# A change to a kernel

A Trainium2 kernel in raw Bass. Each change is traced through the code before it is run; then its result is given, and at the end why.

## The inputs

From the reference program:

~~~python
kernel_name = 'mk_xattn_seq_d2_seqx_r8_2ecdf2'
~~~

The reference program's inputs, by name, type and shape:

~~~text
x: float32 [64, 128, 128]
ctx_1024: float32 [64, 77, 128]
mask_Bx1xSxS2_ff0: float32 [64, 1, 128, 77]
mask_1x1xSxS2_ff0: float32 [1, 1, 128, 77]
mask_1xSxS2_bk1: bool [1, 128, 77]
L0_xattn_ln1_w: float32 [128]
L0_xattn_ln2_w: float32 [128]
L0_xattn_Wq: float32 [128, 1024]
L0_xattn_Wk: float32 [128, 256]
L0_xattn_Wv: float32 [128, 256]
L0_xattn_Wo: float32 [1024, 128]
L0_xattn_Wgate: float32 [128, 512]
L0_xattn_Wup: float32 [128, 512]
L0_xattn_Wdown: float32 [512, 128]
L1_xattn_position_encoding: float32 [1, 512, 128]
L1_xattn_content_bias: float32 [16, 64]
L1_xattn_position_bias: float32 [16, 64]
L1_xattn_segment_encoding: float32 [2, 16, 64]
L1_xattn_segment_bias: float32 [16, 64]
L1_xattn_Wq: float32 [128, 16, 64]
L1_xattn_Wk: float32 [128, 16, 64]
L1_xattn_Wv: float32 [128, 16, 64]
L1_xattn_Wr: float32 [128, 16, 64]
L1_xattn_Wo: float32 [128, 16, 64]
L1_xattn_ln1_gamma: float32 [128]
L1_xattn_ln1_beta: float32 [128]
L1_xattn_W1: float32 [128, 512]
L1_xattn_b1: float32 [512]
L1_xattn_W2: float32 [512, 128]
L1_xattn_b2: float32 [128]
L1_xattn_ln2_gamma: float32 [128]
L1_xattn_ln2_beta: float32 [128]
~~~

## The kernel

This version passes the check below. Parts that the changes do not touch are left out, as marked.

~~~python
from contextlib import ExitStack
import concourse.bass as bass
from concourse import mybir
F32 = mybir.dt.float32
U8 = mybir.dt.uint8
ALU = mybir.AluOpType
ACT = mybir.ActivationFunctionType
AX = mybir.AxisListType
B, S, C, H = 64, 128, 77, 128
NH, D = 16, 64
CC = NH // 2
GKV = 4
# ... lines 13 to 23 left out
def at_least(eng, sem, value):
    if isinstance(value, int) and value <= 0:
        return
    eng.wait_ge(sem, value)
# ... lines 28 to 34 left out
        sp.nop(nofuse=True)
def by_pairs(eng, first, end, step):
    with eng.Fori(first // 2, end // 2) as half:
        for k in range(2):
            step(2 * half + (first % 2 + k), (first + k) % 2)
def bcast_mid(ap, n):
    return ap.unsqueeze(1).to_broadcast([ap.shape[0], n, ap.shape[1]])
def bcast_last(ap, n):
    return ap.unsqueeze(2).to_broadcast([ap.shape[0], ap.shape[1], n])
def layer0(nc, d, x1T, ident, ps, halfneg):
    with ExitStack() as ctx:
# ... lines 46 to 101 left out
        s_ready, s_masked, s_max, s_centred, p_ready = (sem(n) for n in ("s_ready", "s_masked", "s_max", "s_centred", "p_ready"))
        pt_ready, pt_out, pt_out_v = sem("pt_ready"), sem("pt_out"), sem("pt_out_v")
        pv_ready, sum_inv, a_ready = sem("pv_ready"), sem("sum_inv"), sem("a_ready")
        at_ready, at_out, wo_ready, xp_ready = sem("at_ready"), sem("at_out"), sem("wo_ready"), sem("xp_ready")
        sq2_ready, mean2_ready, rstd2_ready, hn_ready = (sem(n) for n in ("sq2_ready", "mean2_ready", "rstd2_ready", "hn_ready"))
        hnt_ready, hnt_out, gate_ready, up_ready = (sem(n) for n in ("hnt_ready", "hnt_out", "gate_ready", "up_ready"))
        tanh_ready, silu_ready, ht_ready = sem("tanh_ready"), sem("silu_ready"), sem("ht_ready")
        down_ready, x1t_out = sem("down_ready"), sem("x1t_out")
        NW = 8
        block = ctx.enter_context(nc.Block())
        @block.sync
        def _(sp):
            def load(b, p):
                dma_after(sp, rope_s_ready, b - 1)
                dma_after(sp, q_ready, b - 1)
                dma_after(sp, kv_ready, b - 1)
                dma_after(sp, s_masked, 2 * (b - 1))
                sp.dma_start(XC[p][:, 0, :], d["x"][b, :, :]).then_inc(x_in[p], 16)
                sp.dma_start(XC[p][0:C, 1, :], d["ctx"][b, :, :]).then_inc(x_in[p], 16)
                sp.dma_start(XT[p][:, :], d["xT"][b, :, :]).then_inc(x_in[p], 16)
                sp.dma_start(CT[p][:, :], d["ctxT"][:, b, :]).then_inc(x_in[p], 16)
                sp.dma_start(MK[p][:, :], d["mask"][b, :, :]).then_inc(x_in[p], 16)
            def load_residual(b, p):
                dma_after(sp, xp_ready, b - 1)
                sp.dma_start(XR[p][:, :], d["x"][b, :, :]).then_inc(xr_in[p], 16)
            sp.wait_ge(pads, 1)
            load(0, 0)
            for t, n in ((wq, "wq0"), (wkv, "wkv0"), (wgu, "wgu"), (lns, "lns")):
                sp.dma_start(t[:, :], d[n]).then_inc(w_in, 16)
            sp.dma_start(rope_q[:, :], d["rope"][:, 0, :]).then_inc(w_in, 16)
            sp.dma_start(rope_k[:, :], d["rope"][0:C, 1, :]).then_inc(w_in, 16)
            sp.dma_start(wo[:, :, :], d["wo0"]).then_inc(w_in, 16)
            sp.dma_start(wd[:, :, :], d["wd"]).then_inc(w_in, 16)
            load(1, 1)
            load_residual(0, 0)
            load_residual(1, 1)
            def both(b, p):
                load(b, p)
                load_residual(b, p)
            by_pairs(sp, 2, B, both)
        @block.tensor
# ... lines 143 to 149 stand in the diff
            def project_kv(f, p):
                at_least(pe, xp_ready, f - 1)
                nc.tensor.matmul(ps[0:C, 2, :], CT[p][:, :], wkv[:, :], start=True, stop=True).then_inc(kv_ready, 1)
            def transpose_probs(m):
                at_least(pe, at_out, 2 * m)
                at_least(pe, a_ready, 3 * m)
                at_least(pe, s_masked, 2 * (m + 1))
                pe.wait_ge(p_ready, 2 * (m + 1))
                for g, bank in enumerate((3, 4, 5, 7)):
                    for n in range(4 * g, 4 * g + 4):
                        mm = nc.tensor.transpose(ps[0:C, bank, (n % 4) * S:(n % 4 + 1) * S], P[:, n, :], ident[:, :])
                    mm.then_inc(pt_ready, 1)
            def transpose_normed(e):
                pe.wait_ge(hn_ready, e + 1)
                nc.tensor.transpose(ps[:, 6, 0:S], HN[:, :], ident[:, :]).then_inc(hnt_ready, 1)
            def gate_up(e):
                pe.wait_ge(hnt_out, e + 1)
                for k in range(FC):
                    mm = nc.tensor.matmul(ps[:, 6, k * S:(k + 1) * S], wgu[:, k * 128:(k + 1) * 128], HNT[:, :],
                                          start=True, stop=True)
                mm.then_inc(gate_ready, 1)
                at_least(pe, pt_out_v, upto_last(e + 2))
                for k in range(FC):
                    mm = nc.tensor.matmul(ps[:, 7, k * S:(k + 1) * S], wgu[:, FF + k * 128:FF + (k + 1) * 128], HNT[:, :],
                                          start=True, stop=True)
                mm.then_inc(up_ready, 1)
            def weigh_values(m, p):
                pe.wait_ge(pt_out, 3 * (m + 1))
                pe.wait_ge(pt_out_v, m + 1)
                for k, (a, z) in enumerate(BANKS):
                    for n in range(a, z):
                        g = n // 4
                        mm = nc.tensor.matmul(ps[:, 3 + k, (n - a) * VW:(n - a + 1) * VW], PT[:, n, :], VA[p][:, g, :],
                                              start=True, stop=True)
                mm.then_inc(pv_ready, 1)
            def transpose_k(f):
                pe.wait_ge(kv_out, f + 1)
# ... lines 187 to 190 left out
            def transpose_q(f, k):
                if k == 0:
                    at_least(pe, silu_ready, f - 1)
                    if isinstance(f, int) and f < 2:
                        at_least(pe, s_masked, 2 * f)
                        at_least(pe, pt_out_v, f)
                    pe.wait_ge(q_roped, f + 1)
                else:
                    at_least(pe, ht_ready, f - 1)
                for c in range(4 * k, 4 * k + 4):
                    mm = nc.tensor.transpose(ps[:, 6 + k, (c % 4) * S:(c % 4 + 1) * S],
                                             QA[:, 2 * c:2 * c + 2, :].rearrange("q u d -> q (u d)"), ident[:, :])
                mm.then_inc(qt_ready, 1)
            def scores(f):
                pe.wait_ge(kt_out, f + 1)
                pe.wait_ge(q_parts, f + 1)
                at_least(pe, x1t_out, f - 1)
                for k in range(2):
                    pe.wait_ge(qt_out, 2 * f + k + 1)
                    for i in range(4):
                        for u in range(2):
                            mm = nc.tensor.matmul(ps[:, S_BANKS[2 * k + u], i * C:(i + 1) * C], QT[64 * u:64 * u + 64, 4 * k + i, :],
                                                  KT[64 * u:64 * u + 64, k, :], start=True, stop=True)
                    mm.then_inc(s_ready, 1)
            def transpose_attn(m):
                pe.wait_ge(a_ready, 3 * (m + 1))
                for k in range(2):
                    for c in range(4 * k, 4 * k + 4):
                        mm = nc.tensor.transpose(ps[:, 3 + k, (c % 4) * S:(c % 4 + 1) * S],
                                                 A[:, c * 128:(c + 1) * 128], ident[:, :])
                    mm.then_inc(at_ready, 1)
            def down(e):
                pe.wait_ge(ht_ready, e + 1)
                at_least(pe, q_parts, upto_last(e + 3))
                at_least(pe, s_masked, 2 * upto_last(e + 2))
                for k in range(FC):
                    nc.tensor.matmul(ps[:, 0, 0:S], wd[:, k, :], HT[:, k, :], start=(k == 0), stop=False)
                nc.tensor.matmul(ps[:, 0, 0:S], XP[:, :], ident[:, :], start=False, stop=True).then_inc(down_ready, 1)
            def project_out(m):
                pe.wait_ge(at_out, 2 * (m + 1))
# ... lines 231 to 239 stand in the diff
                if mid:
                    transpose_probs(t)
                if end:
                    gate_up(t - 1)
                if mid:
                    weigh_values(t, p)
                if front:
                    transpose_k(t + 1)
                    transpose_q(t + 1, 0)
                if end:
                    down(t - 1)
                if front:
                    transpose_q(t + 1, 1)
# ... lines 253 to 267 stand in the diff
        def _(act):
            def kv_evict(f, p):
                act.wait_ge(rstd_ready, f + 1)
                act.wait_ge(kv_ready, f + 1)
                at_least(act, k_parts, f)
                at_least(act, pv_ready, f - 1)
                nc.scalar.activation(KS[:, :], ps[0:C, 2, 0:GKV * D], ACT.Copy, scale=rstd[p][0:C, 1:2])
                nc.scalar.activation(VA[p][:, :, 0:D], ps[0:C, 2, GKV * D:].rearrange("c (g d) -> c g d", g=GKV),
                                     ACT.Copy, scale=rstd[p][0:C, 1:2]).then_inc(kv_out, 1)
            def probs_evict(m):
                for g, bank in enumerate((3, 4, 5)):
                    act.wait_ge(pt_ready, 4 * m + g + 1)
                    if g == 0:
                        at_least(act, pv_ready, m)
                    nc.scalar.copy(PT[:, 4 * g:4 * g + 4, :], ps[0:C, bank, :].rearrange("c (n q) -> c n q", n=4)).then_inc(pt_out, 1)
            def normed_evict(e):
                act.wait_ge(hnt_ready, e + 1)
                at_least(act, up_ready, e)
                nc.scalar.copy(HNT[:, :], ps[:, 6, 0:S]).then_inc(hnt_out, 1)
            def tanh(e):
                act.wait_ge(gate_ready, e + 1)
                at_least(act, silu_ready, e)
                nc.scalar.activation(TH[:, :], ps[:, 6, :], ACT.Tanh, scale=0.5).then_inc(tanh_ready, 1)
            def k_evict(f):
                at_least(act, s_ready, 2 * f)
                act.wait_ge(kt_ready, f + 1)
                nc.scalar.copy(KT[:, :, :], ps[:, 2, 0:2 * C].rearrange("p (a c) -> p a c", a=2)).then_inc(kt_out, 1)
            def q_evict(f, k):
                act.wait_ge(qt_ready, 2 * f + k + 1)
                nc.scalar.copy(QT[:, 4 * k:4 * k + 4, :], ps[:, 6 + k, :].rearrange("c (n q) -> c n q", n=4)).then_inc(qt_out, 1)
            def exps(f):
                for k in range(2):
                    act.wait_ge(s_centred, 2 * f + k + 1)
                    nc.scalar.activation(P[:, 8 * k:8 * k + 8, :], P[:, 8 * k:8 * k + 8, :], ACT.Exp).then_inc(p_ready, 1)
            def attn_evict(m):
                at_least(act, wo_ready, m)
                for k in range(2):
                    act.wait_ge(at_ready, 2 * m + k + 1)
# ... lines 306 to 309 left out
            def step(t, p, front=True, mid=True, end=True):
                if front:
                    kv_evict(t + 1, 1 - p)
                if end:
                    normed_evict(t - 1)
                if mid:
                    probs_evict(t)
                if end:
                    tanh(t - 1)
                if front:
                    k_evict(t + 1)
                    q_evict(t + 1, 0)
                if end:
                    x1_evict(t - 1)
                if front:
                    q_evict(t + 1, 1)
                if mid:
                    attn_evict(t)
                if front:
                    exps(t + 1)
            act.wait_ge(pads, 2)
            step(-1, 1, mid=False, end=False)
            step(0, 0, end=False)
            step(1, 1)
            step(2, 0)
            by_pairs(act, 3, B - 1, step)
            step(B - 1, 1, front=False)
            step(B, 0, front=False, mid=False)
        @block.vector
        def _(dve):
            def mean_squares(f, p):
# ... lines 341 to 344 left out
                nc.vector.tensor_reduce(ss[:, :], sq[:, :, :], AX.X, ALU.add).then_inc(summed, 1)
                dve.wait_ge(summed, f + 1)
                at_least(dve, rstd_ready, f)
                nc.vector.tensor_scalar(ms[:, :], ss[:, :], 1.0 / H, EPS0, ALU.mult, ALU.add).then_inc(mean_ready, 1)
# ... lines 349 to 352 left out
            def rope(f):
# ... lines 354 to 358 left out
                nc.vector.tensor_tensor(QA[:, :, :], q, bcast_mid(rope_s[:, 0:D], NH), ALU.mult)
                nc.vector.tensor_tensor(QB[:, :, 0:D // 2], q[:, :, D // 2:], bcast_mid(rope_s[:, D:D + D // 2], NH), ALU.mult)
                nc.vector.tensor_tensor(QB[:, :, D // 2:], q[:, :, 0:D // 2], bcast_mid(rope_s[:, D + D // 2:], NH),
# ... lines 362 to 366 left out
            def silu(e):
                dve.wait_ge(tanh_ready, e + 1)
                at_least(dve, ht_ready, e)
                nc.vector.scalar_tensor_tensor(SG[:, :], TH[:, :], 1.0, ps[:, 6, :], ALU.add, ALU.mult).then_inc(silu_ready, 1)
# ... lines 371 to 386 left out
            def mask_max(f, p):
                at_least(dve, pt_ready, 4 * f)
                at_least(dve, s_centred, 2 * f)
                for k in range(2):
                    dve.wait_ge(s_ready, 2 * f + k + 1)
# ... lines 392 to 394 left out
                    nc.vector.tensor_tensor(P[:, 8 * k:8 * k + 8, :].rearrange("p (k n) c -> p k n c", k=2), sc, mk,
                                            ALU.add).then_inc(s_masked, 1)
                for k in range(2):
                    dve.wait_ge(s_masked, 2 * f + k + 1)
                    nc.vector.tensor_reduce(MX[:, 8 * k:8 * k + 8], P[:, 8 * k:8 * k + 8, :], AX.X, ALU.max).then_inc(s_max, 1)
            def residual_norm(m, p):
# ... lines 401 to 403 left out
                nc.vector.tensor_tensor(XP[:, :], ps[:, 2, 0:H], XR[p][:, :], ALU.add).then_inc(xp_ready, 1)
# ... lines 405 to 407 left out
                nc.vector.tensor_reduce(ss2[:, :], sq2[:, :], AX.X, ALU.add).then_inc(sq2_ready, 1)
                dve.wait_ge(sq2_ready, 2 * m + 2)
                nc.vector.tensor_scalar(ms2[:, :], ss2[:, :], 1.0 / H, EPS0, ALU.mult, ALU.add).then_inc(mean2_ready, 1)
# ... lines 411 to 413 left out
            def step(t, p, front=True, mid=True, end=True, more=True):
                if front:
                    rope(t + 1)
                if mid:
                    probs_evict(t)
                if end:
                    silu(t - 1)
                if mid:
                    normalise(t)
                if front:
                    mask_max(t + 1, 1 - p)
                    if more:
                        mean_squares(t + 2, p)
                if mid:
                    residual_norm(t, p)
                if front and more:
                    scaled_rope(t + 2, p)
# ... lines 431 to 445 left out
            step(-1, 1, mid=False, end=False)
            step(0, 0, end=False)
            step(1, 1)
            step(2, 0)
            by_pairs(dve, 3, B - 3, step)
            step(B - 3, 1)
            step(B - 2, 0, more=False)
            step(B - 1, 1, front=False)
            step(B, 0, front=False, mid=False)
        @block.gpsimd
        def _(pool):
# ... lines 457 to 460 left out
            def rope_sum(f):
                pool.wait_ge(q_parts, f + 1)
                nc.gpsimd.tensor_tensor(QA[:, :, :], QA[:, :, :], QB[:, :, :], ALU.add).then_inc(q_roped, 1)
            def rope_keys(f):
# ... lines 465 to 471 left out
                nc.gpsimd.tensor_tensor(ka, k, bcast_mid(rope_k[:, 0:D], GKV), ALU.mult)
                nc.gpsimd.tensor_tensor(kb[:, :, 0:h], k[:, :, h:], bcast_mid(rope_k[:, D:D + h], GKV), ALU.mult)
                nc.gpsimd.tensor_tensor(kb[:, :, h:], k[:, :, 0:h], bcast_mid(rope_k[:, D + h:], GKV), ALU.mult).then_inc(k_parts, 1)
                pool.wait_ge(k_parts, f + 1)
                nc.gpsimd.tensor_tensor(KA[:, :], KA[:, :], KB[:, :], ALU.add).then_inc(k_roped, 1)
            def centre(f):
                for k in range(2):
                    pool.wait_ge(s_max, 2 * f + k + 1)
                    nc.gpsimd.tensor_tensor(P[:, 8 * k:8 * k + 8, :], P[:, 8 * k:8 * k + 8, :],
                                            bcast_last(MX[:, 8 * k:8 * k + 8], C), ALU.subtract).then_inc(s_centred, 1)
# ... lines 482 to 485 left out
            def step(t, p, front=True, mid=True, more=True):
                if front:
                    rope_keys(t + 1)
                    rope_sum(t + 1)
                    centre(t + 1)
                    if more:
                        rstd_x(t + 2, p)
                if mid:
                    rstd_mlp(t)
# ... lines 495 to 500 left out
            by_pairs(pool, 3, B - 3, step)
            step(B - 3, 1)
            step(B - 2, 0, more=False)
            step(B - 1, 1, front=False)
def prepare1(nc, d, t, ident, ones, ps):
    MT, GM, WT, U, DW, DC, ctxT = t["MT"], t["GM"], t["WT"], t["U"], t["DW"], t["DC"], t["ctxT"]
    with ExitStack() as ctx:
# ... lines 508 to 598 left out
        def _(dve):
# ... lines 600 to 605 left out
            for c in range(CC):
                dve.wait_ge(r_ready, c + 1)
                nc.vector.tensor_scalar(rS[:, c, :], ps[:, c, 0:J], se0[:, c:c + 1], None, ALU.add).then_inc(rs_out, 1)
# ... lines 609 to 635 left out
            nc.vector.tensor_tensor(WT[:, :, :], WT[:, :, :], bcast_last(bc[:, :], J), ALU.add).then_inc(consts, 1)
# ... lines 637 to 643 left out
def position_terms(nc, t, bd, x1T, ps):
    GM, WT, U = t["GM"], t["WT"], t["U"]
    with ExitStack() as ctx:
# ... lines 647 to 655 left out
        def loop(eng, step):
            step(0, 0)
            step(1, 1)
            by_pairs(eng, 2, S // 2, step)
        @block.scalar
        def _(act):
            def step(k, p):
                at_least(act, g_ready, 3 * (k - 1))
                nc.scalar.copy(xq[p][:, :, :], x1T[:, :, bass.ds(2 * k, 2)].rearrange("p b s -> p s b")).then_inc(xq_ready, 1)
# ... lines 665 to 667 left out
            def step(k, p):
                pe.wait_ge(xq_ready, k + 1)
                at_least(pe, w_added, 3 * (k - 1))
                for g, (a, z) in enumerate(BANKS):
                    nc.tensor.matmul(ps[:, 3 * p + g, 0:(z - a) * CW1], xq[p][:, :, :].rearrange("p s b -> p (s b)"),
                                     GM[:, a:z, bass.ds(S - 2 - 2 * k, CW1)], start=True, stop=True).then_inc(g_ready, 1)
            loop(pe, step)
        @block.vector
        def _(dve):
            def step(k, p):
                at_least(dve, stored[p], 16 * (k - p))
                for g, (a, z) in enumerate(BANKS):
                    dve.wait_ge(g_ready, 3 * k + g + 1)
                    nc.vector.tensor_tensor(ev[p][:, a:z, :], ps[:, 3 * p + g, 0:(z - a) * CW1].rearrange("p (n c) -> p n c", c=CW1),
                                            WT[:, a:z, bass.ds(S - 2 - 2 * k, CW1)], ALU.add).then_inc(w_added, 1)
            loop(dve, step)
        @block.gpsimd
        def _(pool):
            def step(k, p):
                pool.wait_ge(w_added, 3 * k + 3)
                nc.gpsimd.tensor_tensor(ev[p][:, :, :], ev[p][:, :, :], U[:, :, :], ALU.add).then_inc(u_added, 1)
# ... lines 689 to 691 left out
            def step(k, p):
                dma_after(sp, u_added, k + 1)
                for s in range(2):
                    sp.dma_start(bd[:, 2 * k + s, :], ev[p][64 * s:64 * s + 64, :, :].rearrange("b n c -> b (n c)")).then_inc(stored[p], 16)
# ... lines 696 to 698 left out
def layer1(nc, d, t, bd, out, x1T, ident, ps, halfneg):
    MT, DW, DC, ctxT = t["MT"], t["DW"], t["DC"], t["ctxT"]
    with ExitStack() as ctx:
        def sb(name, shape, dt=F32):
            return ctx.enter_context(nc.sbuf_tensor("l1_" + name, shape, dt))
        def sem(name):
            return ctx.enter_context(nc.semaphore("l1_" + name))
        wv = sb("wv", [128, NH * D])
        wo = sb("wo", [128, CC, H])
        w1 = sb("w1", [128, FF])
        w2 = sb("w2", [128, FC, H])
        b1 = sb("b1", [128, FC])
        rows = sb("rows", [128, 5, H])
        seg8 = sb("seg8", [128, C], U8)
        seg = sb("seg", [128, C])
        nm = sb("nm", [128, C])
        XT = [sb(f"XT{p}", [128, S]) for p in range(2)]
        CT = [sb(f"CT{p}", [128, C]) for p in range(2)]
        BD = [sb(f"BD{p}", [128, NH, CW1]) for p in range(2)]
        DS = sb("DS", [128, NH])
        T = sb("T", [128, NH, C])
        Z = sb("Z", [128, NH, 2, C])
        X1 = [sb(f"X1{p}", [128, H]) for p in range(2)]
        VA = [sb(f"VA{p}", [C, NH, VW]) for p in range(2)]
        P = sb("P", [128, NH, C])
        MX = sb("MX", [128, NH])
        PT = sb("PT", [C, NH, S])
        RS = sb("RS", [128, NH])
        A = sb("A", [128, NH * D])
        AT = sb("AT", [128, CC, S])
        Y = sb("Y", [128, 2, H])
        st = sb("st", [128, 2, 6])
        mv = sb("mv", [128, 2, 2])
        ve = sb("ve", [128, 2])
        rs = sb("rs", [128, 2])
        NRM = sb("NRM", [128, 2, H])
        Z1 = sb("Z1", [128, H])
        ZB = sb("ZB", [128, H])
        ZT = sb("ZT", [128, S])
        HT = sb("HT", [128, FC, S])
        OUT = [sb(f"OUT{p}", [128, H]) for p in range(2)]
# ... lines 740 to 746 stand in the diff
        e = {n: sem(n) for n in names}
        NW = 8
        block = ctx.enter_context(nc.Block())
        @block.sync
        def _(sp):
            def load(b, p):
                dma_after(sp, e["t_ready"], b - 1)
                v = bd[b, :, :].rearrange("(k s) e -> s k e", s=2)
                for s in range(2):
                    w = NH * CW1 - 1
                    sp.dma_start(BD[p][s:128:2, :, :].rearrange("q n c -> q (n c)")[:, 0:w], v[s, :, 1 - s:1 - s + w]).then_inc(bd_in[p], 16)
            load(0, 0)
            load(1, 1)
            for tile, n in ((wv, "wv1"), (w1, "w1"), (b1, "b1"), (seg8, "seg"), (nm, "cmask")):
                sp.dma_start(tile[:, :], d[n]).then_inc(w_in, 16)
            sp.dma_start(wo[:, :, :], d["wo1"]).then_inc(w_in, 16)
            sp.dma_start(w2[:, :, :], d["w2"]).then_inc(w_in, 16)
# ... lines 764 to 774 stand in the diff
                sp.wait_ge(stored[p], 16 * (B // 2))
        @block.tensor
        def _(pe):
            def rows_and_segments(f, p, rows_of=True, more=True):
                if rows_of:
                    at_least(pe, e["pt_out_v"], f)
                    at_least(pe, e["v_out"], 2 * f + 2)
                    mm = nc.tensor.transpose(ps[:, 7, 128:256], XT[p][:, :], ident[:, :])
                if more:
                    pe.wait_ge(e["xt_ready"], f + 2)
                    mm = nc.tensor.matmul(ps[:, 7, 0:NH], XT[1 - p][:, :], DW[:, :], start=True, stop=True)
                mm.then_inc(e["dd_ready"], 1)
            def fold_context(f, part):
                if part == 0:
                    at_least(pe, e["s_added"], 3 * f)
                for k in range(3):
                    if part == 1:
                        pe.wait_ge(e["z_out"], 3 * f + k + 1)
                    a, z = Z_HEADS[3 * part + k]
                    for n in range(a, z):
                        w = 2 * C
                        mm = nc.tensor.matmul(ps[:, k, (n - a) * w:(n - a + 1) * w], MT[:, n, :],
                                              ctxT[:, bass.ds(f, 2), :].rearrange("p b c -> p (b c)"), start=True, stop=True)
                    mm.then_inc(e["z_ready"], 1)
            def transpose_probs(m):
                at_least(pe, e["at_out"], 2 * m)
                at_least(pe, e["a_ready"], 3 * m)
                at_least(pe, e["w_ready"], m - 1)
                pe.wait_ge(e["p_ready"], 3 * (m + 1))
                for g, bank in enumerate((3, 4, 5, 7)):
                    if g >= 2:
                        pe.wait_ge(e["v_out"], min(2 * m + g + 1, 2 * B) if isinstance(m, int) else 2 * m + g + 1)
                    if g == 3:
                        pe.wait_ge(e["ds_ready"], m + 2)
                    for n in range(4 * g, 4 * g + 4):
                        mm = nc.tensor.transpose(ps[0:C, bank, (n % 4) * S:(n % 4 + 1) * S], P[:, n, :], ident[:, :])
                    mm.then_inc(e["pt_ready"], 1)
            def transpose_normed(b):
# ... lines 813 to 827 left out
            def values(f, p):
                at_least(pe, e["w_ready"], f - 2)
                at_least(pe, e["a_ready"], 3 * (f - 1))
                pe.wait_ge(e["ds_ready"], f + 1)
                for k, bank in enumerate((5, 7)):
                    nc.tensor.matmul(ps[0:C, bank, :], CT[p][:, :], wv[:, k * 512:(k + 1) * 512], start=True, stop=True) \
                        .then_inc(e["v_ready"], 1)
            def scores(f, p):
                if p == 0:
                    pe.wait_ge(e["z_out"], 3 * f + 6)
                else:
                    pe.wait_ge(e["s_added"], 3 * f)
                for k, (a, z) in enumerate(BANKS):
                    nc.tensor.matmul(ps[:, k, 0:(z - a) * C], XT[p][:, :], Z[:, a:z, p, :],
                                     start=True, stop=True).then_inc(e["s_ready"], 1)
# ... lines 843 to 859 left out
            def step(t, p, front=True, mid=True, end=True, more=True):
                if front:
                    values(t + 1, 1 - p)
                    if p == 1:
                        fold_context(t + 1, 0)
                if mid:
                    transpose_probs(t)
                if front and p == 1:
                    fold_context(t + 1, 1)
                if end:
                    transpose_normed(t - 1)
                    up(t - 1)
                if mid:
                    weigh_values(t, p)
                if front:
                    scores(t + 1, 1 - p)
                    rows_and_segments(t + 1, 1 - p, more=more)
                if mid:
                    transpose_attn(t)
                if end:
                    down(t - 1)
                if mid:
                    project_out(t, p)
            pe.wait_ge(w_in, 16 * NW)
            rows_and_segments(-1, 1, rows_of=False)
            step(-1, 1, mid=False, end=False)
            step(0, 0, end=False)
            step(1, 1)
            step(2, 0)
            by_pairs(pe, 3, B - 3, step)
            step(B - 3, 1)
            step(B - 2, 0, more=False)
            step(B - 1, 1, front=False)
            step(B, 0, front=False, mid=False)
        @block.scalar
        def _(act):
            def fetch(f, p):
                if not isinstance(f, int) or f >= 2:
                    act.wait_ge(e["dd_ready"], f)
                nc.scalar.copy(XT[p][:, :], x1T[:, f, :])
                nc.scalar.copy(CT[p][:, :], ctxT[:, f, :]).then_inc(e["xt_ready"], 1)
            def fold_evict(f, part):
                if part == 0:
                    at_least(act, e["s_ready"], 3 * f)
                for k in range(3 * part, 3 * part + 3):
                    a, z = Z_HEADS[k]
                    act.wait_ge(e["z_ready"], 3 * f + k + 1)
                    nc.scalar.copy(Z[:, a:z, :, :].rearrange("p n b c -> p (n b c)"), ps[:, k % 3, 0:(z - a) * 2 * C]) \
                        .then_inc(e["z_out"], 1)
# ... lines 909 to 924 left out
            def values_evict(f, p):
                at_least(act, e["pv_ready"], f - 1)
                for k in range(2):
                    act.wait_ge(e["v_ready"], 2 * f + k + 1)
                    nc.scalar.copy(VA[p][:, 8 * k:8 * k + 8, 0:D], ps[0:C, 5 + 2 * k, :].rearrange("c (n d) -> c n d", d=D)).then_inc(e["v_out"], 1)
# ... lines 930 to 938 left out
            def step(t, p, front=True, mid=True, end=True, more=True):
                if front and more:
                    fetch(t + 2, p)
                if front:
                    values_evict(t + 1, 1 - p)
                    if p == 1:
                        fold_evict(t + 1, 0)
                if mid:
                    probs_evict(t)
                if front and p == 1:
                    fold_evict(t + 1, 1)
                if end:
                    normed_evict(t - 1)
                    relu(t - 1)
                if mid:
                    attn_evict(t)
                if front:
                    exps(t + 1)
            act.wait_ge(pads, 1)
            act.wait_ge(w_in, 16 * NW)
            fetch(0, 0)
            step(-1, 1, mid=False, end=False)
            step(0, 0, end=False)
            step(1, 1)
            step(2, 0)
            by_pairs(act, 3, B - 3, step)
            step(B - 3, 1)
            step(B - 2, 0, more=False)
            step(B - 1, 1, front=False)
            step(B, 0, front=False, mid=False)
        @block.vector
        def _(dve):
            def rows_and_segments(f, p, rows_of=True, more=True):
                dve.wait_ge(e["dd_ready"], f + 2)
                if more:
                    at_least(dve, e["t_seg"], f + 1)
                    last = nc.vector.tensor_tensor(DS[:, :], ps[:, 7, 0:NH], DC[:, :], ALU.add)
                if rows_of:
                    at_least(dve, e["y_ready"], f - 1)
                    last = nc.vector.tensor_copy(X1[p][:, :], ps[:, 7, 128:256])
                last.then_inc(e["ds_ready"], 1)
            def probs_evict(m):
                dve.wait_ge(e["pt_ready"], 4 * (m + 1))
                at_least(dve, e["pv_ready"], m)
                nc.vector.tensor_copy(PT[:, 12:16, :], ps[0:C, 7, :].rearrange("c (n q) -> c n q", n=4)).then_inc(e["pt_out_v"], 1)
            def normalise(m):
                dve.wait_ge(e["pv_ready"], m + 1)
                at_least(dve, e["a_ready"], 3 * m)
                for k, (a, z) in enumerate(BANKS):
                    o = ps[:, 3 + k, 0:(z - a) * VW].rearrange("p (n d) -> p n d", d=VW)
                    nc.vector.reciprocal(RS[:, a:z].unsqueeze(2), o[:, :, D:VW]).then_inc(e["sum_inv"], 1)
                at_least(dve, e["at_ready"], 2 * m)
                for k, (a, z) in enumerate(BANKS):
                    o = ps[:, 3 + k, 0:(z - a) * VW].rearrange("p (n d) -> p n d", d=VW)
# ... lines 993 to 999 stand in the diff
                for k, (a, z) in enumerate(BANKS):
# ... lines 1001 to 1006 stand in the diff
                    dve.wait_ge(e["s_max"], 3 * f + k + 1)
                    nc.vector.tensor_tensor(P[:, a:z, :], P[:, a:z, :], bcast_last(MX[:, a:z], C), ALU.subtract) \
                        .then_inc(e["s_centred"], 1)
            def layer_norm(k, b, source_ready, outp, done, scale_row, shift_row):
                stat, var, rstd, nrm = (e[n + str(k + 1)] for n in ("stat", "var", "rstd", "nrm"))
                dve.wait_ge(source_ready, b + 1)
                at_least(dve, stat, 2 * b)
                nc.vector.bn_stats(st[:, k, :], Y[:, k, :]).then_inc(stat, 1)
                dve.wait_ge(stat, 2 * b + 1)
                dve.nop(nofuse=True)
                nc.vector.bn_aggr(mv[:, k, :], st[:, k, :]).then_inc(stat, 1)
                dve.wait_ge(stat, 2 * b + 2)
                nc.vector.tensor_scalar(ve[:, k:k + 1], mv[:, k, 1:2], EPS1, None, ALU.add).then_inc(var, 1)
                nc.vector.scalar_tensor_tensor(NRM[:, k, :], Y[:, k, :], mv[:, k, 0:1], rows[:, scale_row, :],
                                               ALU.subtract, ALU.mult).then_inc(nrm, 1)
                dve.wait_ge(nrm, b + 1)
                dve.wait_ge(rstd, b + 1)
                nc.vector.scalar_tensor_tensor(outp, NRM[:, k, :], rs[:, k:k + 1], rows[:, shift_row, :],
                                               ALU.mult, ALU.add).then_inc(done, 1)
            def norm1(m, p):
                dve.wait_ge(e["wo_ready"], m + 1)
                nc.vector.tensor_tensor(Y[:, 0, :], ps[:, 6, 0:H], X1[p][:, :], ALU.add).then_inc(e["y_ready"], 1)
                at_least(dve, e["zt_ready"], m)
                at_least(dve, e["zb_ready"], m)
                layer_norm(0, m, e["y_ready"], Z1[:, :], e["z1_ready"], 0, 1)
            def mlp_residual(b):
                dve.wait_ge(e["down_ready"], b + 1)
                dve.wait_ge(e["zb_ready"], b + 1)
                nc.vector.tensor_tensor(Y[:, 1, :], ps[:, 5, 0:H], ZB[:, :], ALU.add).then_inc(e["w_ready"], 1)
            def norm2(b, p):
                at_least(dve, stored[p], 8 * (b - p))
                layer_norm(1, b, e["w_ready"], OUT[p][:, :], e["out_ready"], 3, 4)
# ... lines 1039 to 1051 stand in the diff
                    norm2(t - 1, 1 - p)
            for p in range(2):
                last = nc.vector.memset(VA[p][:, :, :], 1.0)
            last.then_inc(pads, 1)
            dve.wait_ge(w_in, 16 * NW)
            nc.vector.tensor_copy(seg[:, :], seg8[:, :])
            nc.vector.tensor_scalar(nm[:, :], nm[:, :], -1e30, None, ALU.mult).then_inc(e["seg_ready"], 1)
            rows_and_segments(-1, 1, rows_of=False)
            step(-1, 1, mid=False, end=False)
            step(0, 0, end=False)
            step(1, 1)
            step(2, 0)
            by_pairs(dve, 3, B - 3, step)
            step(B - 3, 1)
            step(B - 2, 0, more=False)
            step(B - 1, 1, front=False)
# ... lines 1068 to 1082 stand in the diff
            def residual_bias(m):
                pool.wait_ge(e["z1_ready"], m + 1)
# ... lines 1085 to 1101 stand in the diff
            step(2, 0)
            by_pairs(pool, 3, B - 3, step)
            step(B - 3, 1)
            step(B - 2, 0, more=False)
            step(B - 1, 1, more=False)
            step(B, 0, mid=False, more=False)
def build(nc, d, out):
    with ExitStack() as ctx:
        def sb(name, shape, dt=F32):
            return ctx.enter_context(nc.sbuf_tensor(name, shape, dt))
        ps = ctx.enter_context(nc.psum_tensor("ps", [128, 8, BANK], F32))
        bd = nc.dram_tensor("bd_scratch", [B, S, NH * CW1], F32, kind="Internal").ap()
        ident = sb("ident", [128, 128])
        ones = sb("ones", [128, 128])
        halfneg = sb("halfneg", [128, 2])
        x1T = sb("x1T", [128, B, S])
        c_in = ctx.enter_context(nc.semaphore("c_in"))
        with nc.Block() as block:
            @block.sync
            def _(sp):
                sp.dma_start(ident[:, :], d["ident"]).then_inc(c_in, 16)
                sp.wait_ge(c_in, 16)
            @block.vector
            def _(dve):
                nc.vector.memset(ones[:, :], 1.0)
                nc.vector.memset(halfneg[:, :], -0.5)
        layer0(nc, d, x1T, ident, ps, halfneg)
        t = {"MT": sb("MT", [128, NH, H]), "DW": sb("DW", [128, NH]), "DC": sb("DC", [128, NH]), "ctxT": sb("ctxT", [128, B, C])}
        with nc.sbuf_tensor("GM", [128, NH, J], F32) as GM, nc.sbuf_tensor("WT", [128, NH, J], F32) as WT, \
                nc.sbuf_tensor("U", [128, NH, CW1], F32) as U:
            t.update(GM=GM, WT=WT, U=U)
            prepare1(nc, d, t, ident, ones, ps)
            position_terms(nc, t, bd, x1T, ps)
        layer1(nc, d, t, bd, out, x1T, ident, ps, halfneg)
def layouts(i):
    import numpy as np
    a = {k: np.asarray(v) for k, v in i.items()}
    L0, L1 = "L0_xattn_", "L1_xattn_"
# ... lines 1140 to 1157 left out
    d["pos"] = a[L1 + "position_encoding"][0, 1:J + 1].T
    small = [a[L1 + "content_bias"], a[L1 + "position_bias"], a[L1 + "segment_bias"],
             a[L1 + "segment_encoding"][0], a[L1 + "segment_encoding"][1]]
    d["small"] = np.stack([s.reshape(CC, 128).T for s in small], axis=1)
# ... lines 1162 to 1165 left out
    d["b1"] = a[L1 + "b1"].reshape(FC, 128).T
# ... lines 1167 to 1187 left out
~~~

## The check

Each version is built for the chip and then run in the instruction-level simulator with its race detector on. The run must end, and the outputs must be finite and agree with the reference within bounds. A version can fail by a data race, a semaphore race, a deadlock, NaN or inf, wrong values, a read of memory that it has not written, or a refusal by the build. The simulator fills memory that was never written with NaN and refuses most reads of bytes that still belong to an earlier tile. The race detector takes semaphore waits and drains, with what follows from them, as order. Queue order serves between TensorE's matmuls and transposes, except in the row-tile case below; on another engine it does not order a compute instruction's write after an earlier compute instruction's read, whatever the distance. It also counts as data races, when nothing orders them, two engines on one PSUM bank and 32-partition quadrant, reads included; two matmuls from different row tiles of one tiling mode into one bank and quadrant; and two Pool instructions in which different Q7 cores both read or both write the same 16 partitions, the cores being counted from each operand's start partition. A wait on an engine's compute instruction covers its earlier compute instructions. Most reads of SBUF or PSUM bytes last written under another tensor's name are refused, padding included.

## Change 1, to the kernel above

~~~diff
--- before.py
+++ after.py
@@ -143,7 +143,7 @@
         def _(pe):
             def project(f, p):
                 at_least(pe, x_in[p], 40 * (f - p) + 80)
-                at_least(pe, s_masked, 2 * f)
+                at_least(pe, s_masked, 2 * f - 1)
                 for k in range(2):
                     mm = nc.tensor.matmul(ps[:, k, :], XT[p][:, :], wq[:, k * 512:(k + 1) * 512], start=True, stop=True)
                 mm.then_inc(q_ready, 1)
@@ -231,9 +231,8 @@
                 for c in range(CC):
                     mm = nc.tensor.matmul(ps[:, 2, 0:H], AT[:, c, :], wo[:, c, :], start=(c == 0), stop=(c == CC - 1))
                 mm.then_inc(wo_ready, 1)
-            def step(t, p, front=True, mid=True, end=True):
-                if front:
-                    project(t + 1, 1 - p)
+            def step(t, p, front=True, mid=True, end=True, more=True):
+                if front:
                     project_kv(t + 1, 1 - p)
                 if end:
                     transpose_normed(t - 1)
@@ -253,15 +252,20 @@
                     scores(t + 1)
                 if mid:
                     transpose_attn(t)
+                if front and more:
+                    project(t + 2, p)
                 if mid:
                     project_out(t)
             pe.wait_ge(w_in, 16 * NW)
             pe.wait_ge(w_scaled, 3)
+            project(0, 0)
             step(-1, 1, mid=False, end=False)
             step(0, 0, end=False)
             step(1, 1)
             step(2, 0)
-            by_pairs(pe, 3, B - 1, step)
+            by_pairs(pe, 3, B - 3, step)
+            step(B - 3, 1)
+            step(B - 2, 0, more=False)
             step(B - 1, 1, front=False)
             step(B, 0, front=False, mid=False)
         @block.scalar
@@ -740,7 +744,7 @@
         w_in, pads = sem("w_in"), sem("pads")
         bd_in = [sem(f"bd_in{p}") for p in range(2)]
         stored = [sem(f"stored{p}") for p in range(2)]
-        names = ("seg_ready xt_ready dd_ready ds_ready t_seg t_mask t_ready z_ready z_out v_ready v_out s_ready s_added s_max "
+        names = ("seg_ready xt_ready dd_ready ds_ready t_seg bd_masked t_ready z_ready z_out v_ready v_out s_ready s_added s_max "
                  "s_centred p_ready pt_ready pt_out pt_out_v pv_ready sum_inv a_ready at_ready at_out wo_ready "
                  "y_ready stat1 var1 rstd1 nrm1 z1_ready zb_ready zt_ready zt_out h_ready ht_out down_ready "
                  "w_ready stat2 var2 rstd2 nrm2 out_ready").split()
@@ -764,11 +768,14 @@
             sp.dma_start(rows[:, :, :], d["rows"].partition_broadcast(128)).then_inc(w_in, 16)
             def step(b, p):
                 load(b, p)
-                store(b - 2, p)
+                store(b - 3, 1 - p)
             def store(b, p):
                 dma_after(sp, e["out_ready"], b + 1)
                 sp.dma_start(out[b, :, :], OUT[p][:, :]).then_inc(stored[p], 16)
-            by_pairs(sp, 2, B, step)
+            load(2, 0)
+            by_pairs(sp, 3, B - 1, step)
+            step(B - 1, 1)
+            store(B - 3, 1)
             store(B - 2, 0)
             store(B - 1, 1)
             for p in range(2):
@@ -993,7 +1000,11 @@
                     dve.wait_ge(e["sum_inv"], 3 * m + k + 1)
                     nc.vector.tensor_tensor(A[:, a * D:z * D].rearrange("p (n d) -> p n d", d=D), o[:, :, 0:D],
                                             bcast_last(RS[:, a:z], D), ALU.mult).then_inc(e["a_ready"], 1)
-            def add_max(f):
+            def add_positions(f, p):
+                dve.wait_ge(e["t_seg"], f + 1)
+                dve.wait_ge(e["bd_masked"], f + 1)
+                nc.vector.tensor_tensor(T[:, :, :], T[:, :, :], BD[p][:, :, 0:C], ALU.add).then_inc(e["t_ready"], 1)
+            def add_terms(f):
                 at_least(dve, e["pt_ready"], 4 * f)
                 at_least(dve, e["s_centred"], 3 * f)
                 dve.wait_ge(e["t_ready"], f + 1)
@@ -1001,6 +1012,7 @@
                     dve.wait_ge(e["s_ready"], 3 * f + k + 1)
                     nc.vector.tensor_tensor(P[:, a:z, :], ps[:, k, 0:(z - a) * C].rearrange("p (n c) -> p n c", c=C),
                                             T[:, a:z, :], ALU.add).then_inc(e["s_added"], 1)
+            def centre(f):
                 for k, (a, z) in enumerate(BANKS):
                     dve.wait_ge(e["s_added"], 3 * f + k + 1)
                     nc.vector.tensor_reduce(MX[:, a:z], P[:, a:z, :], AX.X, ALU.max).then_inc(e["s_max"], 1)
@@ -1039,13 +1051,17 @@
             def step(t, p, front=True, mid=True, end=True, more=True):
                 if mid:
                     probs_evict(t)
+                if front:
+                    add_positions(t + 1, 1 - p)
+                if mid:
                     normalise(t)
                 if front:
-                    add_max(t + 1)
+                    add_terms(t + 1)
                 if end:
                     mlp_residual(t - 1)
                 if front:
                     rows_and_segments(t + 1, 1 - p, more=more)
+                    centre(t + 1)
                 if mid:
                     norm1(t, p)
                 if end:
@@ -1068,15 +1084,13 @@
             step(B, 0, front=False, mid=False)
         @block.gpsimd
         def _(pool):
-            def terms(f, p):
+            def masked_positions(f, p):
+                pool.wait_ge(bd_in[p], 16 * (f - p) + 32)
+                nc.gpsimd.tensor_tensor(BD[p][:, :, 0:C], BD[p][:, :, 0:C], bcast_mid(nm[:, :], NH), ALU.add).then_inc(e["bd_masked"], 1)
+            def segments(f):
                 pool.wait_ge(e["ds_ready"], f + 1)
                 at_least(pool, e["s_added"], 3 * f)
                 nc.gpsimd.tensor_tensor(T[:, :, :], bcast_mid(seg[:, :], NH), bcast_last(DS[:, :], C), ALU.mult).then_inc(e["t_seg"], 1)
-                pool.wait_ge(e["t_seg"], f + 1)
-                nc.gpsimd.tensor_tensor(T[:, :, :], T[:, :, :], bcast_mid(nm[:, :], NH), ALU.add).then_inc(e["t_mask"], 1)
-                pool.wait_ge(e["t_mask"], f + 1)
-                at_least(pool, bd_in[p], 16 * (f - p) + 32)
-                nc.gpsimd.tensor_tensor(T[:, :, :], T[:, :, :], BD[p][:, :, 0:C], ALU.add).then_inc(e["t_ready"], 1)
             def rstd(k, b):
                 pool.wait_ge(e[f"var{k + 1}"], b + 1)
                 nc.gpsimd.tensor_tensor(rs[:, k:k + 1], ve[:, k:k + 1], halfneg[:, 0:1], ALU.pow).then_inc(e[f"rstd{k + 1}"], 1)
@@ -1085,17 +1099,20 @@
                 at_least(pool, e["w_ready"], m)
                 nc.gpsimd.tensor_tensor(ZB[:, :], Z1[:, :], rows[:, 2, :], ALU.add).then_inc(e["zb_ready"], 1)
             def step(t, p, mid=True, end=True, more=True):
+                if more:
+                    masked_positions(t + 2, p)
                 if mid:
                     rstd(0, t)
+                if more:
+                    segments(t + 2)
                 if end:
                     rstd(1, t - 1)
                 if mid:
                     residual_bias(t)
-                if more:
-                    terms(t + 2, p)
             pool.wait_ge(w_in, 16 * NW)
             pool.wait_ge(e["seg_ready"], 1)
-            terms(0, 0)
+            masked_positions(0, 0)
+            segments(0)
             step(-1, 1, mid=False, end=False)
             step(0, 0, end=False)
             step(1, 1)
~~~

### Trace

1. Inventory, in diff order.
 - Layer 0 `project`: wait on `s_masked` drops from `2 * f` to `2 * f - 1`; writes PSUM banks 0 and 1.
 - Layer 0 PE `step`: `project(t + 1, 1 - p)` leaves the front; `project(t + 2, p)` sits between `transpose_attn(t)` and `project_out(t)`; `project(0, 0)` is a prologue; the loop is 3..B-3 with two peeled steps.
 - Names: `t_mask` becomes `bd_masked`.
 - SP: `store(b - 3, 1 - p)`, with a new prologue and tail.
 - DVE: `add_positions` (T, BD), `add_terms` (P, T, banks 0-2), `centre` (P, MX), reordered in `step`.
 - Pool: `terms` splits into `masked_positions` (BD in place) and `segments` (T), reordered.

2. Does every batch get projected once with the right parity? `project(0,0)` comes first; `step(-1,1)` gives project(1,1), `step(0,0)` project(2,0), step 1 project(3,1), step 2 project(4,0). `by_pairs(pe, 3, 61)` has half = 1..29, so t = 3..60 and projects 5..62. `step(61,1)` gives 63; step 62 has `more=False`. The wait `40 * (f - p) + 80` is 80 for f=0 and 1, 160 for f=2, at five DMAs of 16 each per load. All 64 are covered.

3. Is bank 0/1 free at project(t+2)? `scores(t + 1)` precedes it and fills `S_BANKS[2 * k + u]`; the definition of S_BANKS is left out. The wait value is 2(t+2)-1 = 2t+3, the first masked half of batch t+1. This suffices if that half holds banks 0 and 1. Printed evidence: k=0 waits for only the bank-6 Q eviction, k=1 for bank 7 too. Scores take no `a_ready` wait, so banks 3-5 seem excluded. `transpose_q` into 6 and 7 waits `s_masked, 2 * f` in the first trips. The order (0,1) then (6,7) fits, but the line is not printed.

4. Other users of bank 0: `down(t-1)` writes it and x1 eviction reads it. `scores(t+1)` waits `x1t_out, f - 1` = t, so batch t-1 is evicted before scores and hence before project(t+2). Next, `down(t)` in step t+1 waits `q_parts, upto_last(e + 3)` = t+3, which is rope(t+2) finished with the projection. Those two waits keep the earlier projection and `down`'s output in bank 0 apart.

5. Does the longer-lived projection stall anything? project(t+2) waits for mask_max(t+1), which follows `normalise(t)` on DVE and needs scores(t+1), already issued. It precedes DVE's `residual_norm(t)`, which needs project_out(t). The x load of t+2 waits `q_ready`, `kv_ready` and `rope_s_ready` of t+1 and `s_masked` 2(t+1), all met by step t; the preceding `load_residual(t+1)` wants `xp_ready` t, from residual_norm(t-1). No cycle appears.

6. What did the removed front wait cover? `project_kv(t+1)` has its own `xp_ready, f - 1` for bank 2, and CT's arrival was waited for by project(t+1) one step earlier on the same queue. The `q_ready` of t+1 now comes before project_out(t-1), but still after transpose_q(t), so rope(t+1) overwriting QA stays behind those reads. `transpose_normed(t-1)` on bank 6 waits `hn_ready` t, whose XP source follows mask_max(t) on DVE. Nothing is uncovered.

7. SP in layer 1. load(2,0); `by_pairs(sp, 3, 63)` has half = 1..30, b = 3..62, storing 0..59; `step(63,1)` loads 63 and stores 60 from OUT[0]; then 61, 62, 63. Parities agree: b=3, p=1 stores 0 from OUT[0]. Each `stored[p]` reaches 32*16 = 512, the last wait. `norm2(2,0)` wants 16, which store(0) supplies.

8. Could Pool deadlock, with `masked_positions(t+2)` now first in its step? It needs load(t+2), which follows store(t-2) on SP and waits `t_ready` t+1. add_positions(t) and norm2(t-2) are both DVE step t-1. norm2(t-2) needs rstd(1, t-2), in Pool step t-1. Segments(t+1) in that Pool step needs `ds_ready` t+2 and `s_added` 3(t+1), both from DVE step t-1 before its norm1 and norm2. With the former b-2 store the load would have waited on norm2(t-1), whose rstd comes later; the b-3 change removes that.

9. DVE step t: add_positions(t+1) needs segments(t+1) and masked(t+1), both Pool step t-1. `rows_and_segments(t+1)` needs `t_seg` t+2, met. Centre(t+1) now follows `mlp_residual(t-1)`; that waits for down(t-1), which rests on ACT relu(t-1), ahead of exps(t+1) in ACT's order. The full PE `down` and `up` waits are left out. PE's rows matmul shows waits on `pt_out_v`, `v_out` and `xt_ready`, none from centre.

10. Is T safe? Segments(f) on Pool waits `s_added` 3f, past add_terms(f-1). add_positions waits `t_seg, f + 1`; add_terms waits `t_ready, f + 1`, which closes DVE's own read-after-write. Its write after DVE's earlier read of T is ordered through s_added, Pool and t_seg.

11. Is BD safe? Pool waits `16 * (f - p) + 32`: f=0 gives 32, two DMAs; f=2 gives 64. Pool's in-place add touches 0:C; DVE waits `bd_masked`. The next load into BD[p] waits `t_ready` b-1, which is add_positions(b-2), itself after Pool's write. nm is ready at `seg_ready`. The DMA skips only the last of NH*CW1 elements; whether 0:C of head 15 excludes it depends on CW1, unprinted, but the old read used the same columns.

12. P and MX: add_terms keeps `pt_ready` 4f and `s_centred` 3f; centre keeps `s_added` and `s_max`. Pool operands are all SBUF on 128 partitions from 0, so their placement is legal: the Trainium skill bars GpSimd from PSUM. The sum is reordered: BD + (0 or -1e30) + segment, finite and equal within rounding.

13. Weighing: no definite fault was found. The riskiest access is project(t+2) into banks 0 and 1 beside mask_max's second half. `at_least(pe, s_masked, 2 * f - 1)` closes it provided the first half is banks 0 and 1, as the neighbouring waits suggest. The Trainium skill calls a same-bank, same-quadrant overlap a collision, so a race is the alternative. The forecast is a pass.

Verdict before the run: it passes the check (chance of passing: 86 in 100).

### Result

The version passed the check.

## Why change 1 passed

A near version deadlocked:

~~~text
DeadlockException: Deadlock detected!
simulate(): machine quiescent with 27 timeline(s) still parked — deadlock:
  Core 0: PL waits for SP, SP waits for DVE, DVE waits for PL.
  The program has branches, so an instruction said to be still to come may never run.
  Core 0: PL is stuck at I-5021 (TensorTensor, kernel.py:1086): l1_bd_in1 (Sem172) is 32 and must be >= 64. SP I-3068 (DMACopy, kernel.py:761) wou
~~~

From that version to this one:

~~~diff
--- before.py
+++ after.py
@@ -769,9 +769,12 @@
             def step(b, p):
                 load(b, p)
-                store(b - 2, p)
+                store(b - 3, 1 - p)
             def store(b, p):
                 dma_after(sp, e["out_ready"], b + 1)
                 sp.dma_start(out[b, :, :], OUT[p][:, :]).then_inc(stored[p], 16)
-            by_pairs(sp, 2, B, step)
+            load(2, 0)
+            by_pairs(sp, 3, B - 1, step)
+            step(B - 1, 1)
+            store(B - 3, 1)
             store(B - 2, 0)
             store(B - 1, 1)
~~~

The riskiest point is Pool's `masked_positions(t + 2, p)`, moved to the head of its step, ahead of `rstd(1, t - 1)`. It waits for `load(t + 2)`, so no DMA queued earlier on SP may need a later Pool instruction.

With `store(b - 2, p)`, the SP order is load(2), store(0), load(3). Pool's step 1 starts with masked_positions(3, 1), whose wait is 16 * (3 - 1) + 32 = 64; the message shows `l1_bd_in1` at 32, which is load(1) alone. Likely SP sat at store(0), waiting for `out_ready` 1. That comes from norm2(0), which needs rstd(1, 0), queued on Pool behind the stuck instruction. This matches "PL waits for SP, SP waits for DVE, DVE waits for PL"; the cut message does not name the store.

`store(b - 3, 1 - p)` places load(t + 2) behind store(t - 2). That store needs norm2(t - 2), whose rstd is in Pool's step t - 1, already issued. The prologue `load(2, 0)` and the tail stores keep every batch covered.

In the kernel before the change, `store(b - 2, p)` was safe because `terms(t + 2, p)` stood last in Pool's step, after both rstd calls. The rule, that an in-order queue must not wait on work queued behind itself, follows from the code and the message.

On a chip. No chip run of this version is shown, and a pass in the simulator leaves that open.

The trace in hindsight. The forecast was right. Step 8 decided it: it asked whether the moved Pool instruction could deadlock, followed store(t - 2) to rstd(1, t - 2) in Pool's step t - 1, and said the former b - 2 store would have waited on norm2(t - 1), "whose rstd comes later". The near version's run confirms that. Step 3 rested on `S_BANKS`, whose line is left out, and inferred banks 0 and 1 from neighbouring waits; the pass, with the race detector on, settles that doubt for the simulator. Step 9 left part of the PE order open and step 11 left CW1 open; the pass shows neither fails here.

To carry over. When an instruction that waits for a DMA is moved ahead of others in its engine's step, list what stands before that DMA on its issuing queue, and check that none of it needs an instruction now queued behind the moved one.
